# A change to a kernel

A Trainium2 kernel in raw Bass. Each change is traced through the code before it is run; then its result is given, and at the end why.

## The inputs

The reference program's inputs, by name, type and shape:

~~~text
x: float32 [32, 256, 256]
ctx_1024: float32 [32, 256, 256]
L0_xattn_Wq: float32 [256, 256]
L0_xattn_Wk: float32 [256, 256]
L0_xattn_Wv: float32 [256, 256]
L1_xattn_norm1_w: float32 [256]
L1_xattn_norm1_b: float32 [256]
L1_xattn_norm2_w: float32 [256]
L1_xattn_norm2_b: float32 [256]
L1_xattn_norm3_w: float32 [256]
L1_xattn_norm3_b: float32 [256]
L1_xattn_gamma1: float32 [256]
L1_xattn_gamma2: float32 [256]
L1_xattn_fc1_w: float32 [4, 256]
L1_xattn_fc1_b: float32 [4]
L1_xattn_fc2_w: float32 [256, 4]
L1_xattn_fc2_b: float32 [256]
~~~

## The kernel

This version passes the check below. Parts that the changes do not touch are left out, as marked.

~~~python
from contextlib import ExitStack
import concourse.bass as bass
from concourse import mybir
F32 = mybir.dt.float32
BF16 = mybir.dt.bfloat16
I32 = mybir.dt.int32
ALU = mybir.AluOpType
ACT = mybir.ActivationFunctionType
AX = mybir.AxisListType
P = 128
B = 32
N = 256
D = 256
NT = N // P
DC = D // P
TILES = B * NT
NH = 16
DK = D // NH
H = 4
U = H + 2
EPS = 1e-5
VW = 32
SCALE1 = float(D) ** -0.5
RSQRT_SEED = float(0x5F3759DF)
NEWTON = 3
SLOTS = 8
TBANK = (3, 4, 2)
GROUP = TILES // 2
LATE = {26: (0,), 29: (1,), 30: (2,), 31: (3,), 32: (4,), 33: (5,)}
NEXT = {0: (0,), 2: (1,), 3: (2, 3), 4: (4,), 5: (5,)}
SBANK1 = (0, 1, 5)
SLOTS_L = ((0, 1, 3), (3, 1, 2), (5, 1, 1))
SLOTS_R = ((0, 3, 2), (1, 3, 2), (2, 1, 1))
QUADS = B // 4
SLOT = 64
SU = 6 * U
CO = 2 * H + 2
SC = 6 * CO
HP = [(8 * o + 2 * i + e, 8 * o + 2 * i + e + 2) for o in range(2) for e in range(2) for i in (0, 2)]
NHP = len(HP)
COLS = {}
# ... lines 42 to 46 left out
NPAR = _n
def build(nc, x, ctx, x0t, c0t, wqt, wkt, wvt, params, out):
    stack = ExitStack()
    def sb(name, shape, dt=F32):
        return stack.enter_context(nc.sbuf_tensor(name, shape, dt))
    def sem(name):
        return stack.enter_context(nc.semaphore(name))
    psum = stack.enter_context(nc.psum_tensor("psum", [P, 8 * 512], F32))
    bank = [psum[:, 512 * i:512 * (i + 1)] for i in range(8)]
    def tiles(ap, w=256):
        return ap[:, 0:2 * w].rearrange("p (a b) -> p a b", a=2)
    par = sb("par", [P, NPAR])
    ident = sb("ident", [P, P])
    identb = sb("identb", [P, P], BF16)
    sel = sb("sel", [2 * VW, NT * P], BF16)
    meanw = sb("meanw", [P, P])
    scalew = sb("scalew", [P, P])
    x0T, c0T = sb("x0T", [P, DC, N]), sb("c0T", [P, DC, N])
    wqT, wkT, wvT = (sb(n, [P, DC, D]) for n in ("wqT", "wkT", "wvT"))
    qT = sb("qT", [P, 2, N])
    kv = sb("kv", [P, 4 * N + NT * NH * VW])
    kTm = kv[:, 0:4 * N].rearrange("p (e o n) -> p e o n", e=2, o=2)
    v1 = kv[:, 4 * N:4 * N + NT * NH * VW].rearrange("p (t h k) -> p t h k", t=NT, h=NH)
    hmax = sb("hmax", [P, 4, NT])
    hsum = sb("hsum", [P, NT, NH])
    tgt2 = sb("tgt2", [P, NT, D])
    cN, xN = sb("cN", [P, SLOTS, NT * D]), sb("xN", [P, SLOTS, NT * D])
# ... lines 74 to 78 left out
    XT = sb("XT", [P, 4, DC, 2 * N])
    Fall = sb("Fall", [P, B, DC, N])
    nmax = sb("nmax", [P, 2, NT])
    E = sb("E", [P, 2, NT * N])
    PT = sb("PT", [P, 8, NT * N])
# ... lines 84 to 86 left out
    OA = sb("OA", [P, QUADS, NT, 4, H + 1])
    a5c = sb("a5c", [P, DC, H + 1])
    MT = sb("MT", [P, DC, U])
    prodQ = sb("prodQ", [P, DC, (H + 1) ** 2])
    prodK = sb("prodK", [P, DC, U * U])
    Q = sb("Q", [P, (H + 1) ** 2])
    K = sb("K", [P, U * U])
# ... lines 94 to 106 left out
    cutR = wkT[:, :, :].rearrange("p c d -> p (c d)")[:, 0:TILES * U].rearrange("p (t k) -> p t k", k=U)
    sU = sb("sU", [P, 2, TILES, SLOT], BF16)
    sC = sb("sC", [P, TILES, SLOT], BF16)
    co = sb("co", [P, TILES, CO])
    Rt = sb("Rt", [P, DC, CO])
    Rcut = sb("Rcut", [P, DC, CO])
    stR = sb("stR", [P, DC, 2, SLOT], BF16)
    RT = sb("RT", [P, DC * P], BF16)
    sT = sb("sT", [P, 2, 2 * NT * P], BF16)
# ... lines 116 to 120 left out
    OB = sb("OB", [P, TILES, U])
# ... lines 122 to 124 left out
    def c_(name, i=None, w=None):
        a, b = COLS[name]
        return par[:, a:b] if i is None else par[:, a + i:a + i + 1]
    par_in, q_in, k_in, v_in = sem("par_in"), sem("q_in"), sem("k_in"), sem("v_in")
    consts = sem("consts")
    q_mm, k_mm, v_mm = sem("q_mm"), sem("k_mm"), sem("v_mm")
    qT_ok, kT_ok, v1_ok = sem("qT_ok"), sem("kT_ok"), sem("v1_ok")
    s0_mm, max0_ok, exp0_ok = sem("s0_mm"), sem("max0_ok"), sem("exp0_ok")
# ... lines 133 to 144 left out
    oq_mm, oTq_ok, ob_mm, o_saved = sem("oq_mm"), sem("oTq_ok"), sem("ob_mm"), sem("o_saved")
    alg = sem("alg")
    mean_mm, qk_mm, gelu_ok = sem("mean_mm"), sem("qk_mm"), sem("gelu_ok")
    r_mm, rt_ok, zero_ok = sem("r_mm"), sem("rt_ok"), sem("zero_ok")
    st_mm, right_ok = sem("st_mm"), sem("right_ok")
    sT_ok = [sem("sT_even"), sem("sT_odd")]
# ... lines 151 to 159 left out
    PAIRS = B // 2
    EARLY = 3
    LEAD = 1
    def halves(v):
        return v.rearrange("p (t d) -> p t d", t=NT)
    def stat(pair, side, m, t, k):
        return bn[:, pair % 4, side, m, 3 * t + k:3 * t + k + 1]
    def root_of(pair, side, m, t):
        return rstd[:, pair % 4, side, NT * m + t:NT * m + t + 1]
    ALG = {}
    def slots(to, w, place):
        a, step, n = place
        return to[:, :, 0:6 * w].rearrange("p t (s k) -> p t s k", k=w)[:, :, a:a + step * (n - 1) + 1:step, :]
    def repeated(v, n):
        return v.unsqueeze(2).to_broadcast([P, v.shape[1], n, v.shape[2]])
    def EH(n):
        return E[:, n, :] if n < 2 else PT[:, 4 + n, :]
    SBANK = ((bank[3], bank[4]), (bank[2], bank[7]))
    def scored(p):
        return psum[:, 1024 * (1 - p % 2):1024 * (2 - p % 2)]
    def score_bank(p, m):
        return bank[2 * (1 - p % 2) + m]
    TURNS = [(p, 0) for p in range(EARLY)] + [(p, 1) for p in range(EARLY)] \
        + [(p, side) for p in range(EARLY, PAIRS) for side in range(2)]
    def turns_to(p, side):
        return 2 * TURNS.index((p, side)) + 2
    def members(g):
        return slice(GROUP * g, GROUP * (g + 1))
    def couple(v, q, t, half):
        first = 8 * q + 4 * t + 2 * half
        return v[:, first:first + 2, :].rearrange("p m r -> p (m r)")
    block = stack.enter_context(nc.Block())
    @block.sync
    def _(sp):
        sp.dma_start(par[:, :], params).then_inc(par_in, 16)
        for dst, src, arrived in ((x0T, x0t, q_in), (wqT, wqt, q_in), (c0T, c0t, k_in), (wkT, wkt, k_in),
                                  (wvT, wvt, v_in)):
            sp.dma_start(dst[:, :, :], src).then_inc(arrived, 16)
        for p in range(PAIRS):
            if p >= SLOTS // 2:
                sp.wait_ge(t_mm, turns_to(p - SLOTS // 2, 1))
            for src, dst, arrived in ((c_d, cN, c_in), (x_d, xN, x_in)):
                for b in (2 * p, 2 * p + 1):
                    sp.dma_start(dst[:, b % SLOTS, :], src[b, :, :]).then_inc(arrived[b % SLOTS], 16)
        for b in range(B):
            sp.wait_ge(fin_ok, b // 2 + 1)
            sp.dma_start(out_d[b, :, :], Fall[:, b, :, :].rearrange("p c n -> p (c n)")).then_inc(out_done, 16)
        sp.wait_ge(out_done, 16 * B)
    @block.vector
    def _(dve):
        count = [0]
        def link(ins, name=None):
            ins.then_inc(alg, 1)
            count[0] += 1
            dve.wait_ge(alg, count[0])
            if name:
                ALG[name] = count[0]
        def left_cuts(v, left, to, w):
            link(dve.tensor_copy(slots(to, w, SLOTS_L[0]), repeated(v, 3)))
            link(dve.tensor_tensor(left, v, to[:, :, 0:w], ALU.subtract))
            link(dve.tensor_copy(slots(to, w, SLOTS_L[1]), repeated(left, 2)))
            link(dve.tensor_tensor(to[:, :, 5 * w:6 * w], left, to[:, :, 3 * w:4 * w], ALU.subtract))
        def right_cuts(v, left, to, w):
            link(dve.tensor_copy(slots(to, w, SLOTS_R[0]), repeated(v, 2)))
            link(dve.tensor_copy(to[:, :, 5 * w:6 * w], v))
            link(dve.tensor_tensor(left, v, to[:, :, 0:w], ALU.subtract))
            link(dve.tensor_copy(slots(to, w, SLOTS_R[1]), repeated(left, 2)))
            link(dve.tensor_tensor(to[:, :, 2 * w:3 * w], left, to[:, :, w:2 * w], ALU.subtract))
        dve.wait_ge(par_in, 16)
        a5 = c_("a5").rearrange("p (c k) -> p c k", c=DC)
        link(dve.tensor_scalar(w1s[:, :], c_("w1"), SCALE1, None, ALU.mult))
        link(dve.tensor_scalar(b1s[:, :], c_("b1"), SCALE1, None, ALU.mult))
        link(dve.tensor_scalar(fc1s[:, :, :], c_("fc1").rearrange("p (c k) -> p c k", c=DC), 1.0 / SCALE1, None,
                               ALU.mult), "scaled")
        dve.wait_ge(mean_mm, 1)
        link(dve.tensor_tensor(a5c[:, :, :], a5, bank[6][:, 0:H + 1].unsqueeze(1).to_broadcast([P, DC, H + 1]),
                               ALU.subtract))
        for c in range(DC):
            link(dve.tensor_scalar(MT[:, c, 0:H + 1], a5c[:, c, :], c_("w3", c), None, ALU.mult))
            link(dve.tensor_copy(MT[:, c, U - 1:U], c_("b3", c)))
        for dst, src, n in ((prodQ, a5c, H + 1), (prodK, MT, U)):
            for c in range(DC):
                link(dve.tensor_tensor(dst[:, c, :].rearrange("p (i j) -> p i j", i=n),
                                       src[:, c, :].unsqueeze(2).to_broadcast([P, n, n]),
                                       src[:, c, :].unsqueeze(1).to_broadcast([P, n, n]), ALU.mult), "prods")
        def output_operand(part):
            if part == 0:
                link(dve.tensor_tensor(g12[:, :], c_("g1"), c_("g2"), ALU.mult))
                for c in range(DC):
                    link(dve.tensor_scalar(Rt[:, c, 0:H], a5[:, c, 0:H], c_("g2", c), None, ALU.mult))
                    link(dve.tensor_scalar(Rt[:, c, H:CO], MT[:, c, :], g12[:, c:c + 1], None, ALU.mult))
                    link(dve.scalar_tensor_tensor(Rt[:, c, CO - 1:CO], a5[:, c, H:H + 1], c_("g2", c),
                                                  Rt[:, c, CO - 1:CO], ALU.mult, ALU.add))
                dve.wait_ge(zero_ok, 4)
            else:
                left_cuts(Rt[:, :, :], Rcut[:, :, :], stR[:, :, part - 1, :], CO)
                ALG["stR"] = count[0]
        output_operand(0)
        dve.wait_ge(qk_mm, 1)
        link(dve.tensor_copy(Q[:, :], bank[5][:, 0:(H + 1) ** 2]))
        link(dve.tensor_copy(K[:, :], bank[5][:, 64:64 + U * U]), "QK")
        output_operand(1)
        dve.wait_ge(k_mm, 1)
        for e, m in enumerate(("even", "odd")):
            dve.tensor_scalar(kTm[:, e, :, :], tiles(bank[1]), c_(m), None, ALU.mult).then_inc(kT_ok, 1)
        stats = [0]
        def statistics(b, side):
            src, arrived = ((cN, c_in), (xN, None))[side]
            if side == 0:
                dve.wait_ge(c_in[b % SLOTS], 16 * (b // SLOTS + 1))
            elif b < 2:
                dve.wait_ge(y_first, b + 1)
            else:
                dve.wait_ge(y_ok, b - 1)
            dve.bn_stats(bn[:, (b // 2) % 4, side, b % 2, :],
                         src[:, b % SLOTS, :].rearrange("p (t d) -> p d t", t=NT)).then_inc(st_ok, 1)
            stats[0] += 1
        def variances(p):
            sides = slice(1, 2) if p < EARLY else slice(0, 2)
            dve.wait_ge(st_ok, stats[0])
            if p >= EARLY:
                dve.tensor_scalar(nmean[:, p % 4, :].rearrange("p (m t) -> p m t", t=NT),
                                  bn[:, p % 4, 0, :, :].rearrange("p m (t k) -> p m t k", t=NT)[:, :, :, 1],
                                  -1.0, None, ALU.mult).then_inc(nmean_ok, 1)
            dve.tensor_scalar(vps[:, p % 4, sides, :].rearrange("p s (m t) -> p s m t", t=NT),
                              bn[:, p % 4, sides, :, :].rearrange("p s m (t k) -> p s m t k", t=NT)[:, :, :, :, 2],
                              1.0 / D, EPS, ALU.mult, ALU.add).then_inc(vps_ok, 1)
        def normal(b):
            p, m = b // 2, b % 2
            dve.wait_ge(root_ok, p + 1)
            for t in range(NT):
                own = xN[:, b % SLOTS, t * D:(t + 1) * D]
                dve.tensor_scalar(own, own, stat(p, 1, m, t, 1), root_of(p, 1, m, t), ALU.subtract, ALU.mult)\
                    .then_inc(zy_ok, 1)
        for p in range(NHP + 1):
            if p < NHP:
                dve.wait_ge(s0_mm, p + 1)
                if p >= 2:
                    dve.wait_ge(exp0_ok, 4 * (p - 1))
                for m in range(2):
                    dve.tensor_reduce(hmax[:, 2 * (p % 2) + m, :], tiles(SBANK[p % 2][m]), AX.X, ALU.max, negate=True)\
                        .then_inc(max0_ok, 1)
            if p >= 1:
                dve.wait_ge(p0_mm, 2 * p)
                if p >= 4:
                    dve.wait_ge(o0_mm, (p - 4) // 2 + 1)
                dve.tensor_copy(PT[:, 2 * ((p - 1) % 3) + 1, :], bank[6][:, :]).then_inc(pt0_ok[1], 1)
            if p < NHP:
                if p < 2 * EARLY:
                    statistics(p, 0)
                elif p == 2 * EARLY:
                    dve.wait_ge(st_ok, 2 * EARLY)
                    dve.tensor_scalar(nmean[:, 0:EARLY, :].rearrange("p q (m t) -> p q m t", t=NT),
                                      bn[:, 0:EARLY, 0, :, :].rearrange("p q m (t k) -> p q m t k", t=NT)[:, :, :, :, 1],
                                      -1.0, None, ALU.mult).then_inc(vps_first, 1)
                    dve.tensor_scalar(vps[:, 0:EARLY, 0, :].rearrange("p q (m t) -> p q m t", t=NT),
                                      bn[:, 0:EARLY, 0, :, :].rearrange("p q m (t k) -> p q m t k", t=NT)[:, :, :, :, 2],
                                      1.0 / D, EPS, ALU.mult, ALU.add).then_inc(vps_first, 1)
                if p >= 2 * EARLY:
                    dve.memset(sU[:, p - 2 * EARLY, :, SU:SLOT], 0.0).then_inc(zero_ok, 1)
        output_operand(2)
        dve.wait_ge(o0_mm, NHP // 2)
        dve.tensor_copy(oT[:, 1, :], bank[1][:, :]).then_inc(oT_ok[1], 1)
        dve.wait_ge(ot_mm, 1)
        for t in range(NT):
            o = bank[5 + t][:, :].rearrange("p (h k) -> p h k", h=NH)
            dve.reciprocal(hsum[:, t, :].unsqueeze(2), o[:, :, DK:DK + 1]).then_inc(hsum_ok, 1)
        for t in range(NT):
            o = bank[5 + t][:, :].rearrange("p (o e j k) -> p o e j k", o=2, e=2, j=4)
            to = tgt2[:, t, :].rearrange("p (o j e k) -> p o e j k", o=2, j=4, e=2)
            by = hsum[:, t, :].rearrange("p (o e j) -> p o e j", o=2, e=2)
            dve.wait_ge(hsum_ok, t + 1)
            for half in range(2):
                dve.tensor_tensor(to[:, half], o[:, half, :, :, 0:DK],
                                  by[:, half].unsqueeze(3).to_broadcast([P, 2, 4, DK]), ALU.mult).then_inc(tgt2_ok, 1)
        def spread(ap, w):
            return ap.unsqueeze(2).to_broadcast([P, ap.shape[1], w])
        def products(v, m, n):
            w = big[:, 0:GROUP * n * n].rearrange("p (t j i) -> p t j i", t=GROUP, j=n)
            link(dve.tensor_tensor(w, v.unsqueeze(2).to_broadcast([P, GROUP, n, n]),
                                   m.rearrange("p (j i) -> p j i", j=n).unsqueeze(1).to_broadcast([P, GROUP, n, n]),
                                   ALU.mult))
            return w
        def newton(v, y, t):
            link(dve.tensor_tensor(t, y, y, ALU.mult))
            link(dve.scalar_tensor_tensor(t, t, -0.5, v, ALU.mult, ALU.mult))
            link(dve.scalar_tensor_tensor(y, t, 1.5, y, ALU.add, ALU.mult))
        def algebra(g, part):
            G = members(g)
            oa = OA[:, :, :, :, :].rearrange("p q t i k -> p (q t i) k")[:, G, :]
            w5, v, y, t = W5[:, G, :], var[:, G], r3[:, G], t3[:, G]
            if part == 0:
                dve.wait_ge(o_saved, QUADS // 2 * (g + 1))
                link(dve.reciprocal(rA[:, G].unsqueeze(2), oa[:, :, H:H + 1]))
                link(dve.tensor_tensor(hpre[:, G, :], oa[:, :, 0:H], spread(rA[:, G], H), ALU.mult))
                link(dve.tensor_tensor(hpre[:, G, :], hpre[:, G, :], c_("fc1b").unsqueeze(1).to_broadcast([P, GROUP, H]),
                                       ALU.add), ("hpre", g))
            elif part == 1:
                dve.wait_ge(gelu_ok, g + 1)
                dve.wait_ge(zero_ok, 8)
                link(dve.tensor_reduce(w5, products(ha[:, G, :], Q[:, :], H + 1), AX.X, ALU.add))
                link(dve.tensor_tensor(w5, w5, ha[:, G, :], ALU.mult))
                link(dve.tensor_reduce(v, w5, AX.X, ALU.add))
            elif part == 2:
                link(dve.tensor_scalar(v, v, EPS, None, ALU.add))
                link(dve.tensor_scalar(y.bitcast(I32), v.bitcast(I32), 1, None, ALU.logical_shift_right))
                link(dve.tensor_scalar(y.bitcast(I32), y.bitcast(I32), -1.0, RSQRT_SEED, ALU.mult, ALU.add))
                newton(v, y, t)
            elif part == 3:
                newton(v, y, t)
                newton(v, y, t)
                link(dve.tensor_tensor(u[:, G, 0:H + 1], ha[:, G, :], spread(y, H + 1), ALU.mult), ("u", g))
            elif part == 4:
                link(dve.tensor_reduce(uK[:, G, :], products(u[:, G, :], K[:, :], U), AX.X, ALU.add))
            else:
                left_cuts(uK[:, G, :], cut[:, G, 0:U], sU[:, 0, G, :], U)
                ALG["left", g] = count[0]
        for b in range(2):
            dve.wait_ge(tgt2_ok, 2 * NT)
# ... lines 379 to 394 left out
        def maximum(b):
            dve.wait_ge(s_mm, b + 1)
            if b >= 2:
                dve.wait_ge(exp_ok, 2 * b - 2)
            dve.tensor_reduce(nmax[:, b % 2, :], tiles(bank[SBANK1[b % 3]]), AX.X, ALU.max, negate=True)\
                .then_inc(max_ok, 1)
        def by_batch(v, w):
            return v.rearrange("p (t i k) -> p t i k", t=NT, i=4)[:, :, :, 0:w]
        def values(q):
            dve.wait_ge(vb_mm, q + 1)
            if q >= 2:
                dve.wait_ge(oq_mm, q - 1)
            dve.tensor_copy(V1[:, q % 2, :, :, 0:H], by_batch(bank[6][:, 0:N], H)).then_inc(V1_ok, 1)
# ... lines 408 to 436 left out
        def maxima(p):
            dve.wait_ge(s2_mm, p + 1)
            if p >= 2:
                dve.wait_ge(m_mm, p - 1)
            dve.tensor_reduce(nm2[:, p % 2, :, 0:NT], scored(p).rearrange("p (m t k) -> p m t k", m=2, t=NT), AX.X,
                              ALU.max, negate=True).then_inc(max2_ok, 1)
        def turned(p):
            dve.wait_ge(st_mm, p + 1)
            if p >= 2:
                dve.wait_ge(s2_mm, p - 1)
            dve.tensor_copy(sT[:, 1, :], bank[4][:, 0:NT * P].bitcast(BF16)).then_inc(sT_ok[1], 1)
        def collected(q):
            dve.wait_ge(o2_mm, q + 1)
            if q >= 2:
                dve.wait_ge(back_mm, q - 1)
            dve.tensor_copy(o2T[:, q % 2, :], bank[5][:, 0:N]).then_inc(o2T_ok, 1)
        def returned(q):
            own = slice(8 * q, 8 * (q + 1))
            dve.wait_ge(back_mm, q + 1)
            dve.tensor_copy(OB[:, own, :], bank[5][:, 0:NT * P].rearrange("p (t k) -> p t k", k=VW)[:, :, 0:U])\
                .then_inc(o2_saved, 1)
            dve.wait_ge(o2_saved, q + 1)
            dve.reciprocal(rB[:, own].unsqueeze(2), OB[:, own, U - 1:U]).then_inc(h_ok, 1)
            dve.wait_ge(h_ok, q + 1)
            dve.tensor_tensor(co[:, own, H:CO - 1], OB[:, own, 0:H + 1], spread(rB[:, own], H + 1), ALU.mult)\
                .then_inc(co_ok, 1)
        def finish(n):
            own = Fall[:, 2 * n:2 * n + 2, :, :].rearrange("p b c n -> p (b c n)")
            dve.wait_ge(f_mm, n + 1)
            dve.tensor_tensor(own, psum[:, 6 * 512:8 * 512], own, ALU.add).then_inc(fin_ok, 1)
# ... lines 467 to 482 left out
    def _(pool):
        pool.memset(ident[:, :], 0.0).then_inc(consts, 1)
        pool.memset(identb[:, :], 0.0).then_inc(consts, 1)
        pool.memset(sel[:, :], 0.0).then_inc(consts, 1)
        pool.wait_ge(consts, 3)
        pool.affine_select(out=ident[:, :], in_=ident[:, :], compare_op=ALU.not_equal, fill=1.0, base=0,
                           pattern=[[-1, P]], channel_multiplier=1).then_inc(consts, 1)
        pool.affine_select(out=identb[:, :], in_=identb[:, :], compare_op=ALU.not_equal, fill=1.0, base=0,
                           pattern=[[-1, P]], channel_multiplier=1).then_inc(consts, 1)
        for m in range(2):
            if m == 1:
                pool.wait_ge(consts, 6)
            pool.affine_select(out=sel[:, :], in_=sel[:, :], compare_op=ALU.not_equal, fill=1.0, base=-VW * m,
                               pattern=[[-1, NT], [0, P]], channel_multiplier=1).then_inc(consts, 1)
        pool.memset(meanw[:, :], 1.0 / D).then_inc(consts, 1)
        pool.memset(scalew[:, :], SCALE1).then_inc(consts, 1)
        pool.memset(v1[:, :, :, DK:DK + 1], 1.0).then_inc(consts, 1)
        pool.memset(V1[:, :, :, :, H:H + 1], 1.0).then_inc(consts, 1)
        pool.memset(v1[:, :, :, DK + 1:VW], 0.0).then_inc(consts, 1)
        pool.memset(minus_half[:, :], -0.5).then_inc(consts, 1)
        pool.memset(ha[:, :, H:H + 1], 1.0).then_inc(zero_ok, 1)
        pool.memset(u[:, :, U - 1:U], 1.0).then_inc(zero_ok, 1)
        pool.memset(co[:, :, CO - 1:CO], 1.0).then_inc(zero_ok, 1)
        pool.memset(stR[:, :, :, :], 0.0).then_inc(zero_ok, 1)
        pool.memset(nm2[:, :, :, :], 0.0).then_inc(zero_ok, 1)
        pool.memset(sC[:, :, SC:SLOT], 0.0).then_inc(zero_ok, 1)
        def add(b):
            pool.wait_ge(x_in[b % SLOTS], 16 * (b // SLOTS + 1))
            if b == 2:
                pool.wait_ge(tgt2_ok, 2 * NT)
            pool.tensor_tensor(xN[:, b % SLOTS, :], xN[:, b % SLOTS, :], tgt2[:, :, :].rearrange("p t d -> p (t d)"),
                               ALU.add).then_inc(y_ok, 1)
        def root(p):
            sides = slice(1, 2) if p < EARLY else slice(0, 2)
            n = 2 * NT * (1 if p < EARLY else 2)
            pool.wait_ge(vps_ok, p + 1)
            pool.tensor_tensor(rstd[:, p % 4, sides, :].rearrange("p s k -> p (s k)"),
                               vps[:, p % 4, sides, :].rearrange("p s k -> p (s k)"), minus_half[:, 0:n], ALU.pow)\
                .then_inc(root_ok, 1)
        def normal(b):
            p, m = b // 2, b % 2
            if p < EARLY:
                pool.wait_ge(root_first, 1)
            else:
                pool.wait_ge(nmean_ok, p - EARLY + 1)
                pool.wait_ge(root_ok, p + 1)
            for t in range(NT):
                own = cN[:, b % SLOTS, t * D:(t + 1) * D]
                pool.tensor_scalar(own, own, nmean[:, p % 4, NT * m + t:NT * m + t + 1], root_of(p, 0, m, t), ALU.add,
                                   ALU.mult)\
                    .then_inc(zc_ok, 1)
        pool.wait_ge(consts, 13)
        pool.wait_ge(vps_first, 2)
        pool.tensor_tensor(rstd[:, 0:EARLY, 0, :], vps[:, 0:EARLY, 0, :],
                           minus_half[:, 0:EARLY * 2 * NT].rearrange("p (q k) -> p q k", q=EARLY), ALU.pow)\
            .then_inc(root_first, 1)
        for b in range(2 * EARLY):
            normal(b)
        add(2)
# ... lines 542 to 546 left out
        for b in range(B):
# ... lines 548 to 550 left out
            if m == 0 and k + 2 < PAIRS:
                root(k + 2)
            if EARLY <= k + 2 < PAIRS:
                normal(b + 4)
        def right(g):
            G = members(g)
            to, own, left = sU[:, 1, G, :], u[:, G, :], cutR[:, G, :]
            pool.wait_ge(alg, ALG["u", g])
            pool.wait_ge(zero_ok, 8)
            pool.tensor_copy(slots(to, U, SLOTS_R[0]), repeated(own, 2)).then_inc(right_ok, 1)
            pool.tensor_copy(to[:, :, 5 * U:6 * U], own).then_inc(right_ok, 1)
            pool.tensor_copy(co[:, G, 0:H], ha[:, G, 0:H]).then_inc(right_ok, 1)
            pool.wait_ge(right_ok, 6 * g + 3)
            pool.tensor_tensor(left, own, to[:, :, 0:U], ALU.subtract).then_inc(right_ok, 1)
            pool.wait_ge(right_ok, 6 * g + 4)
            pool.tensor_copy(slots(to, U, SLOTS_R[1]), repeated(left, 2)).then_inc(right_ok, 1)
            pool.wait_ge(right_ok, 6 * g + 5)
            pool.tensor_tensor(to[:, :, 2 * U:3 * U], left, to[:, :, U:2 * U], ALU.subtract).then_inc(right_ok, 1)
        def output_cuts(q):
            own = slice(8 * q, 8 * (q + 1))
            to, v, left = sC[:, own, :], co[:, own, :], cut[:, own, :]
            pool.wait_ge(co_ok, q + 1)
            pool.tensor_copy(slots(to, CO, SLOTS_R[0]), repeated(v, 2)).then_inc(sC_ok, 1)
            pool.tensor_copy(to[:, :, 5 * CO:6 * CO], v).then_inc(sC_ok, 1)
            pool.wait_ge(sC_ok, 5 * q + 2)
            pool.tensor_tensor(left, v, to[:, :, 0:CO], ALU.subtract).then_inc(sC_ok, 1)
            pool.wait_ge(sC_ok, 5 * q + 3)
            pool.tensor_copy(slots(to, CO, SLOTS_R[1]), repeated(left, 2)).then_inc(sC_ok, 1)
            pool.wait_ge(sC_ok, 5 * q + 4)
            pool.tensor_tensor(to[:, :, 2 * CO:3 * CO], left, to[:, :, CO:2 * CO], ALU.subtract).then_inc(sC_ok, 1)
        right(0)
        for p in range(2 * QUADS + 5):
            if p == 4:
                right(1)
            if p % 2 == 1 and 3 <= p < 2 * QUADS + 3:
                output_cuts((p - 3) // 2)
    @block.scalar
    def _(act):
        act.wait_ge(q_mm, 1)
        act.activation(qT[:, :, :], tiles(bank[0]), ACT.Copy, scale=float(DK) ** -0.5).then_inc(qT_ok, 1)
        act.wait_ge(v_mm, 1)
        act.wait_ge(consts, 10)
        for t in range(NT):
            act.activation(v1[:, t, :, 0:DK], bank[2][:, t * D:(t + 1) * D].rearrange("p (h k) -> p h k", h=NH),
                           ACT.Copy).then_inc(v1_ok, 1)
        for p in range(NHP + 1):
            if p == 6:
                act.wait_ge(o0_mm, NHP // 4)
                act.activation(oT[:, 0, :], bank[0][:, :], ACT.Copy).then_inc(oT_ok[0], 1)
            if p < NHP:
                for m in range(2):
                    act.wait_ge(max0_ok, 2 * p + m + 1)
                    if p >= 2:
                        act.wait_ge(p0_mm, 2 * (p - 1))
                    n = 2 * (p % 2) + m
                    for t in range(NT):
                        act.activation(EH(n)[:, t * N:(t + 1) * N], SBANK[p % 2][m][:, t * N:(t + 1) * N], ACT.Exp,
                                       bias=hmax[:, n, t:t + 1]).then_inc(exp0_ok, 1)
            if p >= 1:
                act.wait_ge(p0_mm, 2 * p - 1)
                if p >= 4:
                    act.wait_ge(o0_mm, (p - 4) // 2 + 1)
                act.activation(PT[:, 2 * ((p - 1) % 3), :], bank[5][:, :], ACT.Copy).then_inc(pt0_ok[0], 1)
        def evacuate(p, side):
            for c in range(DC):
                n = turns_to(p, side) - 2 + c
                act.wait_ge(t_mm, n + 1)
                own = bank[TBANK[n % 3]]
                if side == 0:
                    if p >= 4:
                        act.wait_ge(s_mm, 2 * (p - 4) + 2)
                        act.wait_ge(vt_mm, (p - 4) // 2 + 1)
                    act.activation(XT[:, p % 4, c, :], own, ACT.Identity, bias=b1s[:, c:c + 1], scale=w1s[:, c:c + 1])\
                        .then_inc(evac_ok, 1)
                else:
                    act.activation(Fall[:, 2 * p:2 * p + 2, c, :], tiles(own), ACT.Identity, bias=c_("b2", c),
                                   scale=c_("w2", c)).then_inc(evac_ok, 1)
        def hidden(g):
            act.wait_ge(alg, ALG["hpre", g])
            act.activation(ha[:, members(g), 0:H], hpre[:, members(g), :], ACT.Gelu).then_inc(gelu_ok, 1)
        for p in range(EARLY):
            evacuate(p, 0)
        evacuate(0, 1)
        for b in range(B + 1):
            k, m = b // 2, b % 2
            if k + 1 < PAIRS and (m == 1 or k + 1 >= EARLY):
                evacuate(k + 1, m)
            if b >= 1:
# ... lines 639 to 654 left out
        def turned(p):
            act.wait_ge(st_mm, p + 1)
            if p >= 2:
                act.wait_ge(s2_mm, p - 1)
            act.activation(sT[:, 0, :], bank[4][:, 0:NT * P].bitcast(BF16), ACT.Copy).then_inc(sT_ok[0], 1)
        def maxima_turned(p):
            act.wait_ge(m_mm, p + 1)
            if p >= 2:
                act.wait_ge(s2m_mm, p - 1)
            act.activation(nm2T[:, p % 2, :], bank[5][0:2 * VW, 0:P // 2].bitcast(BF16), ACT.Copy).then_inc(m_ok, 1)
        def weights(p):
            act.wait_ge(s2m_mm, p + 1)
            if p >= 4:
                act.wait_ge(o2_mm, p // 2 - 1)
            act.activation(PT2[:, p % 4, :, :].rearrange("p m n -> p (m n)"),
                           scored(p), ACT.Exp).then_inc(exp2_ok, 1)
        def output_turned(q):
            act.wait_ge(ct_mm, q + 1)
            if q >= 2:
                act.wait_ge(f_mm, 2 * q - 2)
            act.activation(cT[:, q % 2, :], bank[4][:, 0:NT * P].bitcast(BF16), ACT.Copy).then_inc(cT_ok, 1)
        turned(0)
        for p in range(2 * QUADS + 3):
            if p < PAIRS:
                maxima_turned(p)
            if p % 2 == 0 and p + 2 < PAIRS:
                turned(p + 2)
            if p < PAIRS:
                weights(p)
            if p == 1:
                hidden(1)
            if p % 2 == 0 and p >= 4:
                output_turned((p - 4) // 2)
    @block.tensor
    def _(pe):
        pe.wait_ge(par_in, 16)
        pe.wait_ge(consts, 9)
        a5 = c_("a5").rearrange("p (c k) -> p c k", c=DC)
        for c in range(DC):
            last = pe.matmul(bank[6][:, 0:H + 1], meanw[:, :], a5[:, c, :], start=c == 0, stop=c == DC - 1)
        last.then_inc(mean_mm, 1)
        def operand_products():
            pe.wait_ge(alg, ALG["prods"])
            for dst, w, src, n in ((0, meanw, prodQ, (H + 1) ** 2), (64, scalew, prodK, U * U)):
                for c in range(DC):
                    last = pe.matmul(bank[5][:, dst:dst + n], w[:, :], src[:, c, :], start=c == 0, stop=c == DC - 1)
            last.then_inc(qk_mm, 1)
        for arrived, n, w, src, b, done in ((q_in, 32, wqT, x0T, 0, q_mm), (k_in, 32, wkT, c0T, 1, k_mm)):
            pe.wait_ge(arrived, n)
            for o in range(2):
                for c in range(DC):
                    last = pe.matmul(bank[b][:, o * N:(o + 1) * N], w[:, c, o * P:(o + 1) * P], src[:, c, :],
                                     start=c == 0, stop=c == DC - 1)
            last.then_inc(done, 1)
            if b == 0:
                operand_products()
        pe.wait_ge(v_in, 16)
        for t in range(NT):
            for c in range(DC):
                last = pe.matmul(bank[2][:, t * D:(t + 1) * D], c0T[:, c, t * P:(t + 1) * P], wvT[:, c, :],
                                 start=c == 0, stop=c == DC - 1)
        last.then_inc(v_mm, 1)
        pe.wait_ge(qT_ok, 1)
        pe.wait_ge(kT_ok, 2)
        def turned(p, side):
            z = (cN, xN)[side]
            for c in range(DC):
                n = turns_to(p, side) - 2 + c
                if n >= 3:
                    pe.wait_ge(evac_ok, n - 2)
                for m in range(2):
                    pe.wait_ge((zc_ok, zy_ok)[side], 2 * (2 * p + m) + 2)
                    for t in range(NT):
                        last = pe.transpose(bank[TBANK[n % 3]][:, m * N + t * P:m * N + (t + 1) * P],
                                            z[:, (2 * p + m) % SLOTS, t * D + c * P:t * D + (c + 1) * P], ident[:, :])
                last.then_inc(t_mm, 1)
        for p in range(NHP + 2):
            if p < NHP:
                if p == 1:
                    pe.wait_ge(v1_ok, 2)
                if p >= 2:
                    pe.wait_ge(exp0_ok, 4 * (p - 1))
                for t in range(NT):
                    for m, h in enumerate(HP[p]):
                        o, q, e = h // 8, 32 * ((h % 8) // 2), h % 2
                        last = pe.matmul(SBANK[p % 2][m][:, t * N:(t + 1) * N], qT[q:q + 32, o, t * P:(t + 1) * P],
                                         kTm[q:q + 32, e, o, :], start=True, stop=True)
                last.then_inc(s0_mm, 1)
            if 1 <= p <= NHP:
                if p == 1:
                    pe.wait_ge(alg, ALG["QK"])
                if p >= 2:
                    pe.wait_ge(pt0_ok[0], p - 1)
                    pe.wait_ge(pt0_ok[1], p - 1)
                for m in range(2):
                    pe.wait_ge(exp0_ok, 4 * (p - 1) + 2 * (m + 1))
                    n = 2 * ((p - 1) % 2) + m
                    for k in range(NT):
                        for t in range(NT):
                            last = pe.transpose(bank[5 + m][:, k * N + t * P:k * N + (t + 1) * P],
                                                EH(n)[:, t * N + k * P:t * N + (k + 1) * P], ident[:, :])
                    last.then_inc(p0_mm, 1)
            if p >= 3 and p % 2 == 1:
                f = (p - 3) // 2
                if f == 0:
                    pe.wait_ge(consts, 12)
                    pe.wait_ge(v1_ok, 2)
                for m in range(2):
                    pe.wait_ge(pt0_ok[m], 2 * f + 2)
                for k in range(NT):
                    for j in range(4):
                        h = 8 * (f // 2) + 2 * j + f % 2
                        last = pe.matmul(bank[f // 2][VW * j:VW * (j + 1), (f % 2) * N:(f % 2 + 1) * N], v1[:, k, h, :],
                                         PT[:, 2 * ((2 * f + j // 2) % 3) + j % 2, k * N:(k + 1) * N],
                                         start=k == 0, stop=k == NT - 1, skip_group_check=True)
                last.then_inc(o0_mm, 1)
        for group in range(NH // 4):
            pe.wait_ge(oT_ok[group // 2], 1)
            for t in range(NT):
                last = pe.transpose(bank[5 + t][:, group * P:(group + 1) * P],
                                    oT[:, group // 2, (group % 2) * N + t * P:(group % 2) * N + (t + 1) * P], ident[:, :])
        last.then_inc(ot_mm, 1)
        for p in range(EARLY):
            turned(p, 0)
        def score(b):
            p, m = b // 2, b % 2
            pe.wait_ge(evac_ok, turns_to(p, 1))
            if b >= 3:
                pe.wait_ge(PT_ok, b - 2)
            for t in range(NT):
                for c in range(DC):
                    last = pe.matmul(bank[SBANK1[b % 3]][:, t * N:(t + 1) * N], Fall[:, b, c, t * P:(t + 1) * P],
                                     XT[:, p % 4, c, m * N:(m + 1) * N], start=c == 0, stop=c == DC - 1)
            last.then_inc(s_mm, 1)
        def weights_turned(b):
            pe.wait_ge(exp_ok, 2 * b + 2)
            for k in range(NT):
                for t in range(NT):
                    last = pe.transpose(bank[SBANK1[b % 3]][:, k * N + t * P:k * N + (t + 1) * P],
                                        E[:, b % 2, t * N + k * P:t * N + (k + 1) * P], ident[:, :])
            last.then_inc(et_mm, 1)
        def project(q):
            pe.wait_ge(evac_ok, turns_to(2 * q + 1, 0))
            if q == 0:
                pe.wait_ge(tgt2_ok, 2 * NT)
            else:
                pe.wait_ge(V1_ok, q)
            for c in range(DC):
                for i in range(4):
                    last = pe.matmul(bank[6][VW * i:VW * i + H, 0:N], fc1s[:, c, :],
                                     XT[:, (2 * q + i // 2) % 4, c, (i % 2) * N:(i % 2 + 1) * N],
                                     start=c == 0, stop=c == DC - 1, skip_group_check=True)
            last.then_inc(vt_mm, 1)
        def project_back(q):
            pe.wait_ge(vT_ok, q + 1)
            for t in range(NT):
                last = pe.transpose(bank[6][:, t * P:(t + 1) * P], vT[:, t * P:(t + 1) * P], ident[:, :])
            last.then_inc(vb_mm, 1)
        def apply(q):
            pe.wait_ge(PT_ok, 4 * q + 4)
            pe.wait_ge(V1_ok, q + 1)
            if q >= 1:
                pe.wait_ge(o_saved, q)
            for k in range(NT):
                for i in range(4):
                    last = pe.matmul(bank[7][VW * i:VW * i + H + 1, 0:N], V1[:, q % 2, k, i, :],
                                     PT[:, (4 * q + i) % 8, k * N:(k + 1) * N], start=k == 0, stop=k == NT - 1,
                                     skip_group_check=True)
            last.then_inc(oq_mm, 1)
        def apply_back(q):
            pe.wait_ge(oTq_ok, q + 1)
            for t in range(NT):
                last = pe.transpose(bank[7][:, t * P:(t + 1) * P], oTq[:, t * P:(t + 1) * P], ident[:, :])
            last.then_inc(ob_mm, 1)
        turned(0, 1)
        for b in range(B + 4):
            k, m, q = b // 2, b % 2, b // 4
            if k + 1 < PAIRS and (m == 1 or k + 1 >= EARLY):
                turned(k + 1, m)
            if b < B:
# ... lines 835 to 846 left out
            if b == 30:
                pe.wait_ge(evac_ok, 62)
                pe.wait_ge(alg, ALG["stR"])
                for c in range(DC):
                    last = pe.transpose(bank[4][:, c * P // 2:(c + 1) * P // 2].bitcast(BF16),
                                        stR[:, c, :, :].rearrange("p m r -> p (m r)"), identb[:, :])
                last.then_inc(r_mm, 1)
        def turn(p):
# ... lines 855 to 858 left out
            if p == QUADS:
                pe.wait_ge(alg, ALG["left", 1])
                pe.wait_ge(right_ok, 12)
            for side in range(2):
                for t in range(NT):
                    k = (side * NT + t) * P // 2
                    last = pe.transpose(bank[4][:, k:k + P // 2].bitcast(BF16), couple(sU[:, side, :, :], p // 2, t, p % 2),
                                        identb[:, :])
            last.then_inc(st_mm, 1)
        def scores(p):
            pe.wait_ge(sT_ok[p % 2], p // 2 + 1)
            if p >= 2:
                pe.wait_ge(exp2_ok, p - 1)
            for k in range(NT):
                for m in range(2):
                    rows = slice(SLOT * m, SLOT * m + SU)
                    last = pe.matmul(score_bank(p, m)[:, k * N:(k + 1) * N],
                                     sT[rows, p % 2, k * P:(k + 1) * P], sT[rows, p % 2, NT * P:2 * NT * P],
                                     start=k == 0, stop=True, skip_group_check=True)
            last.then_inc(s2_mm, 1)
        def maxima_turn(p):
            pe.wait_ge(max2_ok, p + 1)
            if p >= 3 and p % 2 == 1:
                pe.wait_ge(o2T_ok, (p - 1) // 2)
            if p >= 4 and p % 2 == 0:
                pe.wait_ge(o2_saved, (p - 2) // 2)
            pe.transpose(bank[5][0:2 * VW, 0:P // 2].bitcast(BF16), nm2[:, p % 2, :, :].rearrange("p m r -> p (m r)"),
                         identb[:, :]).then_inc(m_mm, 1)
        def shift(p):
            pe.wait_ge(m_ok, p + 1)
            for t in range(NT):
                for m in range(2):
                    rows = slice(VW * m, VW * m + NT)
                    last = pe.matmul(tiles(score_bank(p, m))[:, :, t * P:(t + 1) * P],
                                     sel[rows, t * P:(t + 1) * P],
                                     nm2T[rows, p % 2, :].unsqueeze(1).to_broadcast([NT, NT, P]), start=False, stop=True,
                                     skip_group_check=True)
            last.then_inc(s2m_mm, 1)
        def attend(q):
            pe.wait_ge(exp2_ok, 2 * q + 2)
            pe.wait_ge(m_ok, min(2 * q + 3, PAIRS))
            if q == QUADS - 1:
                pe.wait_ge(o2_saved, q)
            for k in range(NT):
                for i in range(4):
                    last = pe.matmul(bank[5][VW * i:VW * i + U, 0:N], u[:, 8 * q + 4 * k + i, :],
                                     PT2[:, (2 * q + i // 2) % 4, i % 2, k * N:(k + 1) * N], start=k == 0, stop=k == NT - 1,
                                     skip_group_check=True)
            last.then_inc(o2_mm, 1)
        def back(q):
            pe.wait_ge(o2T_ok, q + 1)
            pe.wait_ge(m_ok, min(2 * q + 4, PAIRS))
            for t in range(NT):
                last = pe.transpose(bank[5][:, t * P:(t + 1) * P], o2T[:, q % 2, t * P:(t + 1) * P], ident[:, :])
            last.then_inc(back_mm, 1)
        def output_turn(q):
            pe.wait_ge(sC_ok, 5 * q + 5)
            k = min(2 * q + 6, PAIRS - 1)
            pe.wait_ge(sT_ok[k % 2], k // 2 + 1)
            for half in range(2):
                for t in range(NT):
                    k = (half * NT + t) * P // 2
                    last = pe.transpose(bank[4][:, k:k + P // 2].bitcast(BF16), couple(sC, q, t, half), identb[:, :])
            last.then_inc(ct_mm, 1)
        def output(n):
            pe.wait_ge(cT_ok, n // 2 + 1)
            if n >= 1:
                pe.wait_ge(fin_ok, n)
            for c in range(DC):
                for m in range(2):
                    rows = slice(SLOT * m, SLOT * m + SC)
                    last = pe.matmul(bank[6 + m][:, c * N:(c + 1) * N], RT[rows, c * P:(c + 1) * P],
                                     cT[rows, (n // 2) % 2, (n % 2) * N:(n % 2 + 1) * N], start=True, stop=True)
            last.then_inc(f_mm, 1)
        pe.wait_ge(alg, ALG["left", 0])
        pe.wait_ge(right_ok, 6)
        pe.wait_ge(zero_ok, 8)
        pe.wait_ge(PT_ok, B)
        pe.wait_ge(rt_ok, 1)
# ... lines 938 to 940 left out
        for p in range(2 * QUADS + 5):
# ... lines 942 to 949 left out
            if p % 2 == 0:
                if 2 <= p < 2 * QUADS + 2:
                    attend((p - 2) // 2)
                if 4 <= p < 2 * QUADS + 4:
                    output_turn((p - 4) // 2)
            elif 3 <= p < 2 * QUADS + 3:
                back((p - 3) // 2)
            if p >= 5:
                output(p - 5)
    stack.close()
def kernel(**inputs):
# ... lines 961 to 964 left out
    def columns(v):
        return v.reshape(DC, P, -1).transpose(1, 0, 2).reshape(P, -1)
    def by_feature(m):
        return m.T.reshape(DC, P, -1).transpose(1, 0, 2)
    def tokens(m):
        return m.reshape(P, NT, D).transpose(1, 0, 2).reshape(N, D)
# ... lines 971 to 989 left out
    args = [nc.dram_tensor(k, v.shape, mybir.dt.from_np(v.dtype), kind="ExternalInput").ap() for k, v in arrays.items()]
    args.append(nc.dram_tensor("out", (B, P, DC, N), F32, kind="ExternalOutput").ap())
# ... lines 992 to 995 left out
~~~

## The check

Each version is built for the chip and then run in the instruction-level simulator with its race detector on. The run must end, and the outputs must be finite and agree with the reference within bounds. A version can fail by a data race, a semaphore race, a deadlock, NaN or inf, wrong values, a read of memory that it has not written, or a refusal by the build. The simulator fills memory that was never written with NaN and refuses most reads of bytes that still belong to an earlier tile.

## Change 1, to the kernel above

~~~diff
--- before.py
+++ after.py
@@ -255,13 +255,13 @@
                 left_cuts(Rt[:, :, :], Rcut[:, :, :], stR[:, :, part - 1, :], CO)
                 ALG["stR"] = count[0]
         output_operand(0)
-        dve.wait_ge(qk_mm, 1)
-        link(dve.tensor_copy(Q[:, :], bank[5][:, 0:(H + 1) ** 2]))
-        link(dve.tensor_copy(K[:, :], bank[5][:, 64:64 + U * U]), "QK")
         output_operand(1)
         dve.wait_ge(k_mm, 1)
         for e, m in enumerate(("even", "odd")):
             dve.tensor_scalar(kTm[:, e, :, :], tiles(bank[1]), c_(m), None, ALU.mult).then_inc(kT_ok, 1)
+        dve.wait_ge(qk_mm, 1)
+        link(dve.tensor_copy(Q[:, :], bank[5][:, 0:(H + 1) ** 2]))
+        link(dve.tensor_copy(K[:, :], bank[5][:, 64:64 + U * U]), "QK")
         stats = [0]
         def statistics(b, side):
             src, arrived = ((cN, c_in), (xN, None))[side]
@@ -315,9 +315,11 @@
                     dve.tensor_scalar(vps[:, 0:EARLY, 0, :].rearrange("p q (m t) -> p q m t", t=NT),
                                       bn[:, 0:EARLY, 0, :, :].rearrange("p q m (t k) -> p q m t k", t=NT)[:, :, :, :, 2],
                                       1.0 / D, EPS, ALU.mult, ALU.add).then_inc(vps_first, 1)
-                if p >= 2 * EARLY:
-                    dve.memset(sU[:, p - 2 * EARLY, :, SU:SLOT], 0.0).then_inc(zero_ok, 1)
-        output_operand(2)
+                if p == 2 * EARLY:
+                    for side in range(2):
+                        dve.memset(sU[:, side, :, SU:SLOT], 0.0).then_inc(zero_ok, 1)
+                elif p > 2 * EARLY:
+                    output_operand(2)
         dve.wait_ge(o0_mm, NHP // 2)
         dve.tensor_copy(oT[:, 1, :], bank[1][:, :]).then_inc(oT_ok[1], 1)
         dve.wait_ge(ot_mm, 1)
@@ -588,9 +590,9 @@
     def _(act):
         act.wait_ge(q_mm, 1)
         act.activation(qT[:, :, :], tiles(bank[0]), ACT.Copy, scale=float(DK) ** -0.5).then_inc(qT_ok, 1)
-        act.wait_ge(v_mm, 1)
         act.wait_ge(consts, 10)
         for t in range(NT):
+            act.wait_ge(v_mm, t + 1)
             act.activation(v1[:, t, :, 0:DK], bank[2][:, t * D:(t + 1) * D].rearrange("p (h k) -> p h k", h=NH),
                            ACT.Copy).then_inc(v1_ok, 1)
         for p in range(NHP + 1):
@@ -687,18 +689,15 @@
                 output_turned((p - 4) // 2)
     @block.tensor
     def _(pe):
+        pe.wait_ge(consts, 4)
+        for _ in range(10):
+            pe.matmul(bank[4][:, 0:P], ident[:, :], ident[:, :], start=True, stop=True)
         pe.wait_ge(par_in, 16)
         pe.wait_ge(consts, 9)
         a5 = c_("a5").rearrange("p (c k) -> p c k", c=DC)
         for c in range(DC):
             last = pe.matmul(bank[6][:, 0:H + 1], meanw[:, :], a5[:, c, :], start=c == 0, stop=c == DC - 1)
         last.then_inc(mean_mm, 1)
-        def operand_products():
-            pe.wait_ge(alg, ALG["prods"])
-            for dst, w, src, n in ((0, meanw, prodQ, (H + 1) ** 2), (64, scalew, prodK, U * U)):
-                for c in range(DC):
-                    last = pe.matmul(bank[5][:, dst:dst + n], w[:, :], src[:, c, :], start=c == 0, stop=c == DC - 1)
-            last.then_inc(qk_mm, 1)
         for arrived, n, w, src, b, done in ((q_in, 32, wqT, x0T, 0, q_mm), (k_in, 32, wkT, c0T, 1, k_mm)):
             pe.wait_ge(arrived, n)
             for o in range(2):
@@ -706,14 +705,20 @@
                     last = pe.matmul(bank[b][:, o * N:(o + 1) * N], w[:, c, o * P:(o + 1) * P], src[:, c, :],
                                      start=c == 0, stop=c == DC - 1)
             last.then_inc(done, 1)
-            if b == 0:
-                operand_products()
-        pe.wait_ge(v_in, 16)
-        for t in range(NT):
+        def operand_products():
+            pe.wait_ge(alg, ALG["prods"])
+            for dst, w, src, n in ((0, meanw, prodQ, (H + 1) ** 2), (64, scalew, prodK, U * U)):
+                for c in range(DC):
+                    last = pe.matmul(bank[5][:, dst:dst + n], w[:, :], src[:, c, :], start=c == 0, stop=c == DC - 1)
+            last.then_inc(qk_mm, 1)
+        def value_projection(t):
             for c in range(DC):
                 last = pe.matmul(bank[2][:, t * D:(t + 1) * D], c0T[:, c, t * P:(t + 1) * P], wvT[:, c, :],
                                  start=c == 0, stop=c == DC - 1)
-        last.then_inc(v_mm, 1)
+            last.then_inc(v_mm, 1)
+        operand_products()
+        pe.wait_ge(v_in, 16)
+        value_projection(0)
         pe.wait_ge(qT_ok, 1)
         pe.wait_ge(kT_ok, 2)
         def turned(p, side):
@@ -740,6 +745,8 @@
                         last = pe.matmul(SBANK[p % 2][m][:, t * N:(t + 1) * N], qT[q:q + 32, o, t * P:(t + 1) * P],
                                          kTm[q:q + 32, e, o, :], start=True, stop=True)
                 last.then_inc(s0_mm, 1)
+            if p == 0:
+                value_projection(1)
             if 1 <= p <= NHP:
                 if p == 1:
                     pe.wait_ge(alg, ALG["QK"])
~~~

### Trace

**Step 1. The diff, hunk by hunk.**
- DVE start: the `qk_mm` wait and the Q and K copies (bank 5 into `Q`, `K`, semaphore `alg`) move behind `output_operand(1)` and the `kTm` multiplies.
- DVE head loop: both `sU` pad memsets run at p == 6, and `output_operand(2)` moves to p > 6. Touched: `sU`, `stR`, `Rcut`, `zero_ok`, `alg`.
- ACT: `act.wait_ge(v_mm, 1)` becomes `act.wait_ge(v_mm, t + 1)` inside the t loop, behind `consts` 10. Touched: bank 2, `v1`, `v1_ok`.
- PE start: wait for `consts` 4, then ten matmuls of `ident` into bank 4, columns 0 to 127.
- PE: `operand_products()` is called after both projections.
- PE: the value projection is split. Half 0 stays before the `qT_ok` wait, and half 1 follows the scores of p == 0. `v_mm` now reaches 2.

**Step 2. Moved Q and K copies.** Could DVE and PE now wait on each other? DVE runs `output_operand(0)`, which waits `zero_ok` 4 from Pool memsets with no dependence on PE. It then runs `output_operand(1)`, the `kTm` pair after `k_mm`, and finally `dve.wait_ge(qk_mm, 1)`. PE posts `mean_mm`, `q_mm` and `k_mm`, then waits `ALG["prods"]`, a count that DVE passed before `output_operand(0)`. It posts `qk_mm` and only later waits `kT_ok` 2. No cycle appears.

Can bank 5 be overwritten before the copies read it? Its next PE write is the transpose into `bank[5 + m]` at p == 1, behind `pe.wait_ge(alg, ALG["QK"])`. `ALG["QK"]` is the count after the K copy in its new place, and every `link` waits on its own count. The `tensor` block is traced after the `vector` block, so the name exists. Those lines close it. Bank 6 (mean) was read before "prods", so it is free too.

**Step 3. `kTm` issued without a link.** After the two `kTm` writes, the copies write `Q` and `K`. The bytes are disjoint, and bank 1 is only read. PE reads `kTm` after `kT_ok` 2.

**Step 4. Pad memsets and `output_operand(2)`.** HP has 2 × 2 × 2 = 8 entries, so NHP = 8. Under `if p < NHP`, the new branch does nothing for p = 0 to 5. At p = 6 it memsets sides 0 and 1, giving two `zero_ok` increments. At p = 7 it calls `output_operand(2)` once. At p = 8 the outer `if` is false. The total on `zero_ok` is 6 from Pool plus 2 from DVE, so 8 still means all.

Could a DVE increment satisfy `dve.wait_ge(zero_ok, 4)` in place of the `stR` memset? The DVE increments come later in DVE's own stream, so only Pool's first four count.

`left_cuts` at part 2 rewrites `Rcut`, and all its earlier readers were linked. It writes `stR[:, :, 1, :]`, zeroed under the same `zero_ok` 4. `ALG["stR"]` is set from `count[0]` at the new place, still before "hpre" and "left". Its links need only DVE, so the loop cannot stall on another engine there.

**Step 5. Warm-up matmuls.** Is `ident` complete at `consts` 4? Pool's first three increments are the memsets. After `pool.wait_ge(consts, 3)`, the fourth comes from the affine select that writes `ident`. The Trainium skill's PSUM page calls the GpSimd queue strict FIFO, and the later select on `identb` follows in that queue. The operands are fp32 [128, 128] and the output is 128 columns in one bank, which is legal. Bank 4 is next written by the scores of p = 0 with `start=True` on the same engine. No other engine reads it until `s0_mm`. Nothing stale survives.

**Step 6. `v_mm` counts and deadlock.** PE: `value_projection(0)` takes `v_mm` to 1. PE then waits `qT_ok` 1 and `kT_ok` 2, issues p = 0 scores into banks 3 and 4, and `value_projection(1)` takes it to 2. ACT: `qT` copy, `consts` 10, `v_mm` 1, read half 0, `v_mm` 2, read half 1. PE waits `v1_ok` 2 only at p == 1, after it has posted `v_mm` 2. There is no cycle, and each value has one possible increment from PE, whose matmuls complete in program order.

**Step 7. Data in bank 2.** Does the second half's `start=True` spoil the first? It clears written bits over the bank, not data, and half 0 has finished accumulating. The values remain. The second half writes columns 256 to 511 and ACT's first read takes 0 to 255, so the bytes do not overlap either.

**Step 8. Access order on bank 2.** Is ACT's read of half 0 ordered against PE's write of half 1?
- The read is `bank[2][:, 0:256]`, on all 128 partitions, released by `v_mm` 1.
- The write is `bank[2][:, 256:512]`, on all 128 partitions, four quadrants, by two matmuls.
- Between `v_mm` 1 and that write, PE waits only `v_in`'s successors: `qT_ok` 1, `kT_ok` 2. `qT_ok` is ACT's increment from the instruction before the value reads. `kT_ok` comes from DVE, whose stream at that point waits on nothing that ACT does after `qT`.
- The read's own signal is `v1_ok`, and PE's first wait on it is at p == 1, after the write.

So no chain runs from the read to the write. In the other direction, `v_mm` 1 precedes the write, so the read is not forced behind it. Before the change one `v_mm` covered both halves, so PE had finished with bank 2 before ACT touched it.

The Trainium skill's PSUM page says a TensorE write and a ScalarE read of one bank and quadrant at the same time raise a collision even on disjoint columns, and that guarding must be by bank and quadrant, not by address. This pair is exactly that.

**Step 9. Could timing hide it?** DVE's two `kTm` multiplies may delay PE past ACT's read, or `consts` 10 and a late `v_in` may bring them together. If `wvT` lands last, `kT_ok` is already at 2. PE then goes from half 0 through the eight p = 0 score instructions straight to half 1, while ACT spends a few hundred nanoseconds on its 256-column read. `wvT` is the last of the input DMAs issued in that group, so overlap is plausible. A detector that goes by ordering does not need the overlap.

**Step 10. Remaining places.** Bank 2's next use, the scores of p = 1 through `SBANK[1]`, lies behind `v1_ok` 2. `c0T` and `wvT` are now read later, and the printed lines overwrite neither. Any aliases in the left-out buffer lines cannot be judged.

**Step 11. Weighing.** The moved copies, the pads, the warm-up and the semaphore counts all hold. The one fault is the unordered pair on bank 2: ACT's `v1` half 0 read against PE's `value_projection(1)` write. The bytes are disjoint, so values would be finite and right in a run without collisions; the expected failure is therefore a bank-conflict report. The remaining doubt is whether the detector judges by bank or by bytes. The forecast is a data race of the PSUM bank kind.

Verdict before the run: it fails with a data race (chance of passing: 27 in 100).

### Result

The version failed with a data race.

~~~text
PsumBankConflict: PSUM bank conflict (core 0): PE WRITE(psum) and the earlier Activation READ(psum) both use PSUM bank 2, partitions 0-31, and nothing orders them: the earlier instruction is Activation instruction #2 and engine PE is only synchronized with Activation instructions through #1.
Prior Instruction I-1416 : ACT Activation wait:S[v_mm]>=1 out=[dt.float32@kv_set+1024:[[2048, 128], [32, 16], [1, 16]]] in=[dt.float32@psum_set+1024:[[4096, 128], [1, 256]], 0, 1, 0] func=ActivationFunctionType.Copy  update:S[v1_ok]++1
Current Instruction I-2074 :  PE Matmult out=[dt.float32@psum_set+1280:[[4096, 128], [1, 256]]] in=[dt.float32@wvT_set:[[512, 128], [1, 256]], dt.float32@c0T_set+128:[[512, 128], [1, 128]]] start_tensor_calc=True stop_tensor_calc=False tile_size=(128, 128) tile_position=(0, 0) 
~~~

## Trying a fix

Step 8 found this fault: Activation instruction #2 is the half-0 `v1` copy at `v_mm` 1 (psum offset 1024), and I-2074 writes half 1 (offset 1280) in bank 2. PE reaches only ACT #1, the `qT` copy; `v1_ok` 1 supplies the missing order.

~~~diff
--- before.py
+++ after.py
@@ -747,4 +747,5 @@
                 last.then_inc(s0_mm, 1)
             if p == 0:
+                pe.wait_ge(v1_ok, 1)
                 value_projection(1)
             if 1 <= p <= NHP:
~~~

The first `v1_ok` increment belongs to the half-0 copy, so the bank-2 write now follows that read. The copy needs only `consts` 10 and `v_mm` 1, both posted without half 1, so no cycle arises; the second increment follows the counted one and `v_mm` 2. The half-1 read already waits for its write. Remaining risk is an unseen alias of `wvT` or `c0T`, whose reads now come later; it weighs little. Chance of passing: 88 in 100.

The patched version passed the check.

The run confirms that `pe.wait_ge(v1_ok, 1)` orders the half-0 read before the half-1 write and brings no deadlock; the patched version was not run on a chip. The patch cures the fault and keeps the split, giving up the overlap of that read with that write. "needs only `consts` 10 and `v_mm` 1" is false: ACT's copy also stands behind `act.wait_ge(q_mm, 1)`, posted before half 0.

## Why change 1 failed

The rule that decides the case is that PSUM must be guarded by bank and quadrant, not by address; the Trainium skill's PSUM page states it. The original kernel was protected by its single `v_mm` increment after both halves, with `act.wait_ge(v_mm, 1)` before any read.

On a chip, an overlap raises `PSUM_COLLISION` and the read can return wrong data, by the skill page; whether these two overlap in time is not run.

The trace in hindsight. The forecast of the trace was right, and step 8 decided it. A false statement stands in step 9: "the eight p = 0 score instructions". The loops run NT = 2 by the two heads of `HP[0]`, so there are 4 matmuls; the verdict does not depend on it. The result settles step 11's doubt: the detector judges by bank, since the columns are disjoint. Nor does "`kT_ok` is already at 2" follow there from `wvT` landing last: DVE raises `kT_ok` after `k_mm` and `output_operand(1)`, and nothing orders that before the arrival of `wvT`. Step 9's timing remains an estimate, not run. Step 6's "only at p == 1" is true of the first such wait alone: PE waits `v1_ok` 2 again at p == 3, where `f == 0`, and the verdict does not change. Step 10 left aliases in the left-out lines open, and the check reported none in the patched version. That version keeps the moved copies, pads and warm-up that steps 2 to 5 closed.

To carry over. When one completion count over a PSUM bank is split so that a reader starts after the first part, check that the write of the second part and that read, on two engines, are ordered by a wait, or lie in different banks or different 32-partition quadrants. Disjoint columns are not enough.
